# A change to a kernel

A Trainium2 kernel in raw Bass. Each change is traced through the code before it is run; then its result is given, and at the end why.

## The inputs

From the reference program:

~~~python
kernel_name = 'mk_metaformer_d1_conv_nchw128_r2_3658d8'
~~~

The reference program's inputs, by name, type and shape:

~~~text
x: float32 [16, 64, 56, 56]
L0_conv_qkv_w: float32 [64, 192]
L0_conv_qkv_b: float32 [192]
L0_conv_lepe_w: float32 [64, 1, 3, 3]
L0_conv_wo_w: float32 [64, 64]
L0_conv_wo_b: float32 [64]
L0_ffn_sigma: float32 [16]
L0_ffn_phi: float32 [2048, 16]
L0_ffn_M_u: float32 [4, 3, 64, 64]
L0_ffn_M_phi_plus: float32 [4, 16, 64, 64]
L0_ffn_M_phi_minus: float32 [4, 16, 64, 64]
L0_ffn_log_weights: float32 [4]
L0_ffn_gumbel: float32 [4]
~~~

## The kernel

This version passes the check below. Parts that the changes do not touch are left out, as marked.

~~~python
from contextlib import ExitStack
import concourse.bass as bass
from concourse import mybir
F32 = mybir.dt.float32
BF16 = mybir.dt.bfloat16
I32 = mybir.dt.int32
U32 = mybir.dt.uint32
ALU = mybir.AluOpType
ACT = mybir.ActivationFunctionType
AX = mybir.AxisListType
C = 64
SIDE = 56
TOKENS = SIDE * SIDE
NWIN = 7
WINDOWS = NWIN * NWIN
WS = SIDE // NWIN
PX = WS * WS
ROW = NWIN * PX
# ... lines 19 to 29 left out
MCUT = 4
# ... lines 31 to 35 left out
NA, NB = 49, 64
AL = 32
PAIRS = AL // 2
# ... lines 39 to 41 left out
BRANCHES = 4
# ... lines 43 to 58 left out
def at(n, size=1):
    return bass.ds(value_of(n), size)
def attention(nc, x, qkv_w, qkv_b, lepe_w, wo_w, wo_b, mats, x2_dram, u_dram):
# ... lines 62 to 65 left out
    with ExitStack() as ctx:
        def sb(name, shape, dt=F32):
            return ctx.enter_context(nc.sbuf_tensor(name, shape, dt))
        def sem(name):
            return ctx.enter_context(nc.semaphore(name))
        q_dram = nc.dram_tensor("q_dram", (duos, NWIN, 4, len(TERMS), HD * HP, ROW), BF16).ap()
        k_dram = nc.dram_tensor("k_dram", (duos, 4, len(TERMS), HD * HP, TOKENS), BF16).ap()
# ... lines 73 to 91 left out
        XP = sb("XP", [128, TOKENS])
# ... lines 93 to 95 left out
        VH = sb("VH", [128, WS + 2, PAD])
# ... lines 97 to 117 left out
        Kexp = [sb(f"Kexp{b}", [QROWS, HP, TOKENS], BF16) for b in range(2)]
# ... lines 119 to 126 left out
        MT = [sb(f"MT{part}", [NMAX, 2, PX], BF16) for part in range(2)]
# ... lines 128 to 138 left out
        ps = ctx.enter_context(nc.psum_tensor("ps", [128, 8, 512], F32))
# ... lines 140 to 224 left out
        block = ctx.enter_context(nc.Block())
# ... lines 226 to 232 left out
        def hold(eng, name, s, value):
            if not isinstance(value, int) or value > 0:
                eng.wait_ge(s, value_of(value))
                eng.sem_inc(gate[name], 1)
        def bodies(eng, body):
            body(0, True, False)
            with eng.Fori(1, duos - 1) as d:
# ... lines 240 to 248 left out
        def _(sp):
# ... lines 250 to 276 left out
            def store_q(e, i):
                hold(sp, "sp", q_part2, e * NWIN + i + 1)
                for n, (part, _) in enumerate(TERMS):
                    sp.dma_start(q_dram[at(e), i, :, n].rearrange("a b c x -> (a b) c x"), Pq[:, part, :])\
                        .then_inc(q_stored, 16)
            def store_k(e, i):
                hold(sp, "sp", k_part2, e * NWIN + i + 1)
                for n, (_, part) in enumerate(TERMS):
                    sp.dma_start(k_dram[at(e), :, n, :, i * ROW:i * ROW + ROW].rearrange("a b c x -> (a b) c x"),
                                 Pk[:, part, :]).then_inc(k_stored, 16)
# ... lines 287 to 336 left out
            def store_x2(d, i):
# ... lines 338 to 340 left out
                sp.dma_start(x2_dram[at(d * (2 * C), 2 * C), i * ROW:i * ROW + ROW],
# ... lines 342 to 368 left out
            def slot(d, u, first, last):
# ... lines 370 to 374 left out
                load = late(d, u, first)
# ... lines 376 to 396 left out
                if load is not None:
                    store_x2(*load)
# ... lines 399 to 444 left out
        def _(pool):
# ... lines 446 to 462 left out
            def fetch_k(u, w):
                pool.load(regs, idxrow[0:1, u // NWIN, bass.ds((u % NWIN * NWIN + w) * TOPK, TOPK)])
            def gather_k(u, w):
                b = u // NWIN
                src = Kexp[b][:, :, :].bitcast(I32)
                dst = Ksel[u % 2][:, :, :, :, :].bitcast(I32)
                win = [pool.snap(r, min_val=0, max_val=WINDOWS - 1) for r in regs]
                for k in range(TOPK):
                    nc.gpsimd.tensor_copy(dst[:, w, :, k, :], src[:, :, bass.ds(win[k] * (PX // 2), PX // 2)])\
                        .then_inc(k_gathered, 1)
            def split_max(g, u, part):
                m, done = u % 2, g * 8 + 4 * part
                cols = slice(0, MCUT) if part == 0 else slice(MCUT, NWIN)
                whole, rest = Mx[m][:, :, cols], Mr[:, :, cols]
                hold(pool, "pool", max_done, g * 14 + (2 * MCUT if part == 0 else 14))
# ... lines 478 to 495 left out
            def slot(d, u, first, last):
                g = d * UNITS + u
                e = d + 1
                load = late(d, u, first)
                for w in range(NWIN):
# ... lines 501 to 516 left out
                    if w == 4 and load is not None:
                        square2(load[0] * NWIN + load[1], e * NWIN + (0 if last else min(u, LAST) + 1))
# ... lines 519 to 525 left out
        def _(act):
# ... lines 527 to 530 left out
            for m in range(2):
                half = slice(C * m, C * m + C)
                for k, out in enumerate((wq, wk)):
# ... lines 534 to 574 left out
            def fetch_v(u, w):
                act.load(regs, idxrow[0:1, u // NWIN, bass.ds((u % NWIN * NWIN + w) * TOPK, TOPK)])
            def gather_v(g, u, w):
# ... lines 578 to 580 left out
                for k in range(TOPK):
                    half = slice(PX * (k % 2), PX * (k % 2) + PX)
                    nc.scalar.activation(Vsel[par][half, w, k // 2], Vpx[b][half, bass.ds(win[k], 1)],
# ... lines 584 to 625 left out
            def slot(d, u, first, last):
                g = d * UNITS + u
                e = d + 1
                load = late(d, u, first)
# ... lines 630 to 632 left out
                for w in range(NWIN):
# ... lines 634 to 643 left out
                    if w == 6 and load is not None:
                        inv_std2(load[0] * NWIN + load[1])
# ... lines 646 to 663 left out
                    if w == 5 and load is not None:
                        log_var2(load[0] * NWIN + load[1])
# ... lines 666 to 697 left out
        def _(dve):
# ... lines 699 to 707 left out
            for k, out in enumerate((bq, bk)):
# ... lines 709 to 720 left out
            def pool_windows(t, i):
                hold(dve, "dve", xn_ready, t + 1)
                nc.vector.tensor_reduce(xm[:, i * NWIN:i * NWIN + NWIN], Xn[:, :].rearrange("c (w x) -> c w x", w=NWIN),
                                        AX.X, ALU.add).then_inc(xm_ready, 1)
            def rest_q(t):
                hold(dve, "dve", q_part0, t + 1)
                nc.vector.scalar_tensor_tensor(out=Rq[:, :], in0=misc, scalar=bq[:, 0:1], in1=Pq[:, 0, :],
                                               op0=ALU.add, op1=ALU.subtract).then_inc(q_res, 1)
# ... lines 729 to 731 left out
            def rest_k(t):
                hold(dve, "dve", k_part0, t + 1)
                nc.vector.scalar_tensor_tensor(out=Rk[:, :], in0=misc, scalar=bk[:, 0:1], in1=Pk[:, 0, :],
                                               op0=ALU.add, op1=ALU.subtract).then_inc(k_res, 1)
# ... lines 736 to 738 left out
            def keep_vt(t, sub):
# ... lines 740 to 743 left out
                nc.vector.tensor_tensor(Vt[:, :, w0 * HEADS:(w0 + nw) * HEADS, 0:HD],
                                        ps[0:PX, MISC, 0:nw * 128].rearrange("q (m w e) -> q m w e", m=2, e=HD),
                                        bvt[:, :, 0:nw * HEADS, :], ALU.add).then_inc(vt_sb, 1)
# ... lines 747 to 749 left out
            def window_qk(e):
                hold(dve, "dve", win_ready, e + 1)
                nc.vector.tensor_scalar(qw[:, :], ps[:, MISC, 0:WINDOWS], bq[:, 0:1], None, ALU.add).then_inc(win_sb, 1)
                nc.vector.tensor_scalar(kw[:, :], ps[:, MISC, C:C + WINDOWS], bk[:, 0:1], None, ALU.add).then_inc(win_sb, 1)
# ... lines 754 to 765 left out
            def tap(t, i, k):
                src = VH[:, k // 3:k // 3 + WS, k % 3:k % 3 + SIDE]
                out = Lp[:, :].rearrange("c (y x) -> c y x", y=WS)
                if k == 0:
# ... lines 770 to 773 left out
                    nc.vector.tensor_scalar(out, src, taps[:, 0:1], None, ALU.mult).then_inc(tap_done, 1)
                else:
                    hold(dve, "dve", tap_done, t * 9 + k)
                    nc.vector.scalar_tensor_tensor(out=out, in0=src, scalar=taps[:, k:k + 1], in1=out,
                                                   op0=ALU.mult, op1=ALU.add).then_inc(tap_done, 1)
            def add_conv(t):
                hold(dve, "dve", conv_ready, t + 1)
                hold(dve, "dve", xc_loaded, t * 16 + 16)
                nc.vector.scalar_tensor_tensor(out=XC[:, :], in0=misc, scalar=wob[:, 0:1], in1=XC[:, :],
                                               op0=ALU.add, op1=ALU.add).then_inc(conv_added, 1)
# ... lines 784 to 788 left out
            def copy_max(g, part):
                hold(dve, "dve", mt_ready, g * 2 + part + 1)
                nc.vector.tensor_copy(MT[part][:].rearrange("r h x -> r (h x)"),
# ... lines 792 to 799 left out
            def add(d, u, g):
# ... lines 801 to 804 left out
                part = XP[rows, i * ROW:i * ROW + ROW].rearrange("c (y w x) -> c w y x", y=WS, w=NWIN)
                nc.vector.tensor_tensor(part, part, ps[rows, MISC, 0:ROW].rearrange("c (w y x) -> c w y x", y=WS, w=NWIN),
                                        ALU.add).then_inc(proj_added, 1)
# ... lines 808 to 844 left out
            def slot(d, u, first, last):
                g = d * UNITS + u
                e = d + 1
                load = late(d, u, first)
# ... lines 849 to 854 left out
                for w in range(NWIN):
# ... lines 856 to 882 left out
                    if w == 6 and prev:
                        add(d if u > 0 else d - 1, (u - 1) % UNITS, g - 1)
# ... lines 885 to 892 left out
                    if w == 3 and load is not None:
                        centre2(load[0] * NWIN + load[1], load[1])
# ... lines 895 to 904 left out
                    if w == 6 and load is not None:
                        scale2(load[0] * NWIN + load[1])
# ... lines 907 to 919 left out
            add(duos - 1, UNITS - 1, g)
# ... lines 921 to 923 left out
        def _(pe):
# ... lines 925 to 1003 left out
            def transpose_max(g, u, part, n):
                hold(pe, "pe", m_split, g * 8 + 4 * part + 4)
# ... lines 1006 to 1008 left out
            def scores_t(g, u, w):
                k = (u * NWIN + w) % 2
                part = 0 if w < MCUT else 1
                if w in (0, MCUT):
                    hold(pe, "pe", mt_copied, g * 2 + part + 1)
                hold(pe, "pe", exp_done, g * NWIN + w - 1)
                for c in range(2):
                    for p in range(HP):
# ... lines 1017 to 1019 left out
                        last = mm(out, each[:, p * NWIN + w:p * NWIN + w + 1].broadcast_to([NMAX, 128]),
                                  MT[part][:].rearrange("r h x -> r (h x)"), start=False, stop=True)
# ... lines 1022 to 1064 left out
            def slot(d, u, first, last):
                g = d * UNITS + u
                e = d + 1
                load = late(d, u, first)
# ... lines 1069 to 1082 left out
                for w in range(NWIN):
# ... lines 1084 to 1096 left out
                    if w == 3 and load is not None:
                        late_t = load[0] * NWIN + load[1]
                        mean2(late_t, load[1], load[0] * UNITS + NWIN + load[1], *empty)
                        empty = (cen2_ready, late_t + 1)
                    if w == 5 and load is not None:
# ... lines 1102 to 1153 left out
def mixer(nc, u_dram, x2_dram, sigma, phi, m_u, m_plus, m_minus, log_weights, gumbel,
          dft, fwd, inv, idft, inmask, outmask, out_dram):
    n_img = u_dram.shape[0]
    COLS = n_img * C
    RA = 2 * AL
    s1_dram = nc.dram_tensor("s1_dram", (n_img, 2, AL, NB, C), F32).ap()
    sp_dram = nc.dram_tensor("sp_dram", (2, AL, NB, KAP), F32).ap()
    z_dram = nc.dram_tensor("z_dram", (AL, n_img, 4, 2, 16 * C), F32).ap()
    y1_dram = nc.dram_tensor("y1_dram", (n_img // 2, 2, AL, NB, 2 * C), F32).ap()
    with ExitStack() as outer:
        def sem(name):
            return outer.enter_context(nc.semaphore(name))
        gate = {e: sem(f"mgate_{e}") for e in ("pe", "act", "dve", "pool", "sp")}
        def hold(eng, name, s, value):
            eng.wait_ge(s, value)
            eng.sem_inc(gate[name], 1)
        def in_two(n):
            return slice(0, n // 16 * 16), slice(n // 16 * 16, n)
        def tensor(ctx, name, shape, dt=F32):
            return ctx.enter_context(nc.sbuf_tensor(name, shape, dt))
        ps = outer.enter_context(nc.psum_tensor("mps", [128, 8, 512], F32))
        E2 = tensor(outer, "E2", [2 * RA, BRANCHES - 1, 2 * NA])
        filters = outer.enter_context(ExitStack())
        Mbd = tensor(filters, "Mbd", [128, C, 2, C])
        with ExitStack() as ctx:
            raw = tensor(ctx, "raw", [128, BRANCHES, C * C])
            D1 = tensor(ctx, "D1", [2 * NA, 2 * RA])
            D4 = tensor(ctx, "D4", [2 * NA, BRANCHES, 2 * RA])
            Ei = tensor(ctx, "Ei", [2 * RA, NA])
# ... lines 1183 to 1190 left out
            step = tensor(ctx, "step", [128, BRANCHES])
# ... lines 1192 to 1194 left out
            inm = tensor(ctx, "inm", [2 * NA, BRANCHES, 4])
            inms = tensor(ctx, "inms", [2 * NA, 4])
            outm = tensor(ctx, "outm", [2 * RA, BRANCHES, 4 * NA])
            outs = tensor(ctx, "outs", [2 * RA, 4 * NA])
# ... lines 1199 to 1201 left out
            pht = tensor(ctx, "pht", [NA, NB, KPHI])
            U = [tensor(ctx, f"U{k}", [2 * NA, C, NB]) for k in range(2)]
            S1 = [tensor(ctx, f"S1{k}", [2 * RA, NB, C]) for k in range(2)]
            fil = S1[0][0:NA].rearrange("a c d -> a (c d)")[:, 0:KAP * NB].rearrange("a (k c) -> a k c", k=KAP)
            Sp = S1[1][0:RA].rearrange("r c d -> r (c d)")[:, 0:NB * KAP].rearrange("r (c k) -> r c k", k=KAP)
# ... lines 1207 to 1222 left out
            block = ctx.enter_context(nc.Block())
            N_WS = 11
            @block.sync
            def _(sp):
# ... lines 1227 to 1229 left out
                sp.dma_start(pht[0:32], phi.rearrange("(a c) k -> a c k", c=NB)).then_inc(ws_loaded, 16)
                sp.dma_start(outm[:].rearrange("r i x -> r (i x)"), outmask.partition_broadcast(2 * RA)).then_inc(ws_loaded, 16)
                sp.wait_ge(cleared, 1)
                for j in range(2):
                    sp.dma_start(D1[NA * j:NA * j + NA, RA * j:RA * j + RA], dft).then_inc(ws_loaded, 16)
                    sp.dma_start(Ei[RA * j:RA * j + RA, :], idft).then_inc(ws_loaded, 16)
                    sp.dma_start(inm[NA * j:NA * j + NA], inmask).then_inc(ws_loaded, 16)
# ... lines 1237 to 1241 left out
                def load(k, p):
                    hold(sp, "sp", s1_mm, p * 8 + 8)
                    src = u_dram[bass.ds(p * 2, 2)].rearrange("j a c b -> (j a) (c b)")
                    for rows in in_two(2 * NA):
                        sp.dma_start(U[k][rows].rearrange("a c b -> a (c b)"), src[rows]).then_inc(u_in[k], 16)
                def store(k, p):
                    hold(sp, "sp", s1_act, p * 4 + 8)
                    hold(sp, "sp", s1_dve, p * 4 + 8)
                    sp.dma_start(s1_dram[bass.ds(p * 2, 2)].rearrange("j r a c d -> (j r a) (c d)"),
                                 S1[k][:].rearrange("r c d -> r (c d)")).then_inc(s1_stored[k], 16)
                load(0, 0)
                load(1, 1)
# ... lines 1254 to 1256 left out
                with sp.Fori(0, n_img // 4 - 1) as q:
                    for k in range(2):
                        load(k, q * 2 + (k + 2))
                        store(k, q * 2 + k)
                store(0, n_img // 2 - 2)
                store(1, n_img // 2 - 1)
# ... lines 1263 to 1272 left out
            def _(act):
# ... lines 1274 to 1279 left out
                for n in range(5):
                    k0, nk = 8 * n, min(8, KAP - 8 * n)
                    act.wait_ge(phi_mm, n + 1)
                    nc.scalar.activation(Sp[:, :, k0:k0 + nk].rearrange("r c k -> r k c"),
                                         ps[0:RA, n, 0:nk * NB].rearrange("r (k c) -> r k c", k=nk),
# ... lines 1285 to 1297 left out
                with act.Fori(0, n_img // 4) as q:
# ... lines 1299 to 1301 left out
            def _(dve):
# ... lines 1303 to 1307 left out
                for i in range(BRANCHES):
                    nc.vector.memset(step[:, i:i + 1], float(i))
# ... lines 1310 to 1316 left out
                step_done(nc.vector.tensor_tensor(gum[:, :], gum[:, :], z8[:, 0:4], ALU.add))
# ... lines 1318 to 1320 left out
                step_done(nc.vector.tensor_reduce(tot[:, :], ex[:, :], AX.X, ALU.add))
# ... lines 1322 to 1327 left out
                step_done(nc.vector.tensor_scalar(one[:, :], step[:, :], idf[:, 0:1], None, ALU.is_equal))
                step_done(nc.vector.tensor_tensor(dif[:, :], one[:, :], z8[:, 0:4], ALU.subtract))
                step_done(nc.vector.tensor_tensor(wgt[:, :], dif[:, :], z8[:, 0:4], ALU.add))
# ... lines 1331 to 1341 left out
                for src, dst in ((inm, inms), (outm, outs)):
                    p = dst.shape[0]
                    step_done(nc.vector.tensor_scalar(dst[:, :], src[:, 0, :], one[0:p, 0:1], None, ALU.mult))
                    for i in range(1, BRANCHES):
                        step_done(nc.vector.scalar_tensor_tensor(out=dst[:, :], in0=src[:, i, :], scalar=one[0:p, i:i + 1],
                                                                 in1=dst[:, :], op0=ALU.mult, op1=ALU.add))
                for cls in range(4):
                    nc.vector.tensor_scalar(D4[:, cls, :], D1[:, :], inms[:, cls:cls + 1], None, ALU.mult)
                for cls in range(3):
                    for h, mask in enumerate((cls, 3)):
                        rows = slice(RA * h, RA * h + RA)
                        last = nc.vector.tensor_tensor(E2[rows, cls, NA * h:NA * h + NA], Ei[rows, :],
                                                       outs[rows, mask * NA:mask * NA + NA], ALU.mult)
                last.then_inc(mats_ready, 1)
                def choose(h, i):
                    rows = slice(C * h, C * h + KAP)
                    dst = Mbd[rows, :, h, :].rearrange("p e d -> p d e")
                    if i == 0:
                        step_done(nc.vector.tensor_scalar(dst, raw[rows, 0, :].rearrange("p (d e) -> p d e", e=C), wgt[rows, 0:1], None, ALU.mult))
                    else:
                        step_done(nc.vector.scalar_tensor_tensor(out=dst, in0=raw[rows, i, :].rearrange("p (d e) -> p d e", e=C), scalar=wgt[rows, i:i + 1],
                                                                 in1=dst, op0=ALU.mult, op1=ALU.add))
                def evacuate(k, q):
                    p = q * 2 + k
                    for m in range(1, 8, 2):
                        cls, d0, nd = CUTS[m]
                        c0, w = CLASSES[cls]
                        hold(dve, "dve", s1_mm, p * 8 + (m + 17))
                        if m == 1:
                            hold(dve, "dve", s1_stored[k], q * 16 + 16)
                        nc.vector.tensor_copy(S1[k][:, c0:c0 + w, d0:d0 + nd].rearrange("r c d -> r d c"),
                                              ps[:, m, :].rearrange("r (d c) -> r d c", c=w)).then_inc(s1_dve, 1)
                dve.wait_ge(phi_stored, 16)
                dve.wait_ge(m_loaded, 16 * 6)
                for q in range(2):
                    for n in range(4):
                        if n % 2 == 0:
                            evacuate(n // 2, q)
                        choose(q, n)
                with dve.Fori(2, n_img // 4) as q:
                    for k in range(2):
                        evacuate(k, q)
            @block.tensor
            def _(pe):
                mm = nc.tensor.matmul
                pe.wait_ge(fil_step, 1)
                for n in range(5):
                    k0, nk = 8 * n, min(8, KAP - 8 * n)
                    mm(ps[0:RA, n, 0:nk * NB], D1[0:NA, 0:RA], fil[:, k0:k0 + nk, :].rearrange("a k c -> a (k c)"),
                       start=True, stop=True).then_inc(phi_mm, 1)
                pe.wait_ge(phi_sb, 5)
                pe.wait_ge(mats_ready, 1)
                with pe.Fori(0, n_img // 4) as q:
                    for k in range(2):
                        p = q * 2 + k
                        hold(pe, "pe", u_in[k], q * 32 + 32)
                        for m, (cls, d0, nd) in enumerate(CUTS):
                            c0, w = CLASSES[cls]
# ... lines 1400 to 1405 stand in the diff
            Iv = tensor(ctx, "Iv", [128, 2, 2 * NB])
            Sf = tensor(ctx, "Sf", [128, 2, KAP])
            Sin = tensor(ctx, "Sin", [128, 2, COLS])
            Gs = tensor(ctx, "Gs", [128, 2, NB, C])
            Uh = [tensor(ctx, f"Uh{k}", [128, n_img, 2, NB]) for k in range(2)]
            Vh = tensor(ctx, "Vh", [128, 2, NB])
            Zs = [tensor(ctx, f"Zs{k}", [128, 2, 8 * C]) for k in range(2)]
            Zr = [tensor(ctx, f"Zr{k}", [128, n_img, C]) for k in range(2)]
            Ys = [tensor(ctx, f"Ys{k}", [128, COLS]) for k in range(2)]
            nil = tensor(ctx, "mnil", [1, 16])
            in_loaded = sem("in_loaded")
            sf_loaded = sem("sf_loaded")
            iv_loaded = sem("iv_loaded")
            v_mm = sem("v_mm")
            v_sb = sem("v_sb")
            g_mm = sem("g_mm")
            g_act = sem("g_act")
            g_dve = sem("g_dve")
            uh_mm = sem("uh_mm")
            uh_act = sem("uh_act")
            uh_dve = sem("uh_dve")
            z_mm = sem("z_mm")
            z_act = sem("z_act")
            z_dve = sem("z_dve")
            z_stored = [sem(f"z_stored{k}") for k in range(2)]
            z_loaded = [sem(f"z_loaded{k}") for k in range(2)]
            i_mm = sem("i_mm")
            i_act = sem("i_act")
            i_dve = sem("i_dve")
            y_stored = [sem(f"y_stored{k}") for k in range(2)]
            b_init = sem("b_init")
            block = ctx.enter_context(nc.Block())
            Z_BANK, I_BANK = 4, 6
            @block.sync
            def _(sp):
                def load_in(p):
                    for r in range(2):
                        half = slice(NB * r, NB * r + NB)
                        for k in range(2):
                            sp.dma_start(Sin[half, k, :].rearrange("c (b d) -> c b d", d=C),
                                         s1_dram[:, r, bass.ds(p * 2 + k, 1)].rearrange("b a c d -> (a c) b d"))\
                                .then_inc(in_loaded, 16)
                    sp.dma_start(Fw[:], fwd[:, bass.ds(p * 2, 2), 0:4 * NB]).then_inc(in_loaded, 16)
                def load_sf(p):
                    for r in range(2):
                        half = slice(NB * r, NB * r + NB)
                        sp.dma_start(Sf[half], sp_dram[r].rearrange("a c k -> c a k")[:, bass.ds(p * 2, 2), :])\
                            .then_inc(sf_loaded, 16)
                    sp.dma_start(Fv[:], fwd[:, bass.ds(p * 2, 2), 4 * NB:6 * NB]).then_inc(sf_loaded, 16)
                def load_inverse(p):
                    sp.dma_start(Iv[:], inv[:, bass.ds(p * 2, 2), :]).then_inc(iv_loaded, 16)
                def store_inverse(p):
                    for k in range(2):
                        hold(sp, "sp", i_act, p * 2 + (k + 2))
                        hold(sp, "sp", i_dve, p * 2 + (k + 2))
                        for r in range(2):
                            half = slice(NB * r, NB * r + NB)
                            sp.dma_start(y1_dram[:, r, bass.ds(p * 2 + k, 1)].rearrange("q a c x -> (a c) q x"),
                                         Ys[k][half, :].rearrange("c (q x) -> c q x", x=2 * C)).then_inc(y_stored[k], 16)
                def turn(p):
                    for k in range(2):
                        hold(sp, "sp", z_act, p * 2 + (k + 2))
                        hold(sp, "sp", z_dve, p * 2 + (k + 2))
                        for q in range(4):
                            sp.dma_start(z_dram.rearrange("a b q v x -> q a b v x")[q][bass.ds(p * 2 + k, 1)]
                                         .rearrange("a b v x -> (a b) v x"),
                                         Zs[k][32 * q:32 * q + 2 * n_img].rearrange("b j x -> b (j x)")).then_inc(z_stored[k], 16)
                    for k in range(2):
                        hold(sp, "sp", z_stored[k], p * 64 + 80)
                        hold(sp, "sp", i_mm, p * 4 + 4)
                        sp.dma_start(Zr[k][:, :, :], z_dram[bass.ds(p * 2 + k, 1)]
                                     .rearrange("a b q v (j e) -> (a q v j) b e", e=C)).then_inc(z_loaded[k], 16)
                sp.wait_ge(b_init, 1)
                load_sf(0)
                load_in(0)
                load_inverse(0)
                sp.wait_ge(v_mm, 1)
                load_sf(1)
                sp.wait_ge(uh_mm, 8)
                load_in(1)
                turn(0)
                def step(p, last):
                    if not last:
                        hold(sp, "sp", v_mm, p + 1)
                        load_sf(p + 1)
                    store_inverse(p - 1)
                    load_inverse(p)
                    if not last:
# ... lines 1494 to 1500 stand in the diff
                for k in range(2):
                    sp.wait_ge(y_stored[k], PAIRS * 32 + 16)
            def copy_g(eng, name, copy, s, odd, p):
                hold(eng, name, z_mm, p * 4 + 1)
                for n in range(odd, 16, 2):
                    hold(eng, name, g_mm, p * 16 + (n + 1))
                    copy(Gs[:, :, :, 4 * n:4 * n + 4].rearrange("p a b e -> p (a b) e"),
                         ps[:, n % 4, :].rearrange("p (e x) -> p x e", e=4)).then_inc(s, 1)
            def copy_uh(eng, name, copy, s, odd, p):
                for n in range(odd, 8, 2):
                    hold(eng, name, uh_mm, p * 8 + (n + 1))
                    copy(Uh[n // 4][:, n % 4 * 4:n % 4 * 4 + 4].rearrange("p b v x -> p (b v x)"), ps[:, n % 4, :]).then_inc(s, 1)
            def copy_z(eng, name, copy, s, odd, p):
                for t in range(odd, 4, 2):
                    if t < 2:
                        hold(eng, name, z_stored[0], p * 64 + 16)
                    else:
                        hold(eng, name, z_stored[1], p * 64 + 16)
                    hold(eng, name, z_mm, p * 4 + (t + 2))
                    copy(Zs[t // 2][:, t % 2, :], ps[:, Z_BANK + odd, :]).then_inc(s, 1)
            def copy_inverse(eng, name, copy, s, odd, p):
                for k in range(2):
                    hold(eng, name, i_mm, p * 4 + (2 * k + odd + 5))
                    hold(eng, name, y_stored[k], p * 32 + 16)
                    copy(Ys[k][:, 512 * odd:512 * odd + 512], ps[:, I_BANK + odd, :]).then_inc(s, 1)
            @block.scalar
            def _(act):
                def copy(out, in_):
                    return nc.scalar.activation(out, in_, ACT.Copy)
                act.wait_ge(b_init, 1)
                def step(p, first):
                    hold(act, "act", v_mm, p + 1)
                    copy(Vh[0:KAP].rearrange("k a x -> k (a x)"), ps[0:KAP, I_BANK, 0:128]).then_inc(v_sb, 1)
                    copy_g(act, "act", copy, g_act, 0, p)
                    if not first:
                        copy_inverse(act, "act", copy, i_act, 0, p - 1)
                    copy_uh(act, "act", copy, uh_act, 0, p)
                    copy_z(act, "act", copy, z_act, 0, p)
                step(0, True)
                with act.Fori(1, PAIRS) as p:
                    step(p, False)
                copy_inverse(act, "act", copy, i_act, 0, PAIRS - 1)
            @block.vector
            def _(dve):
                copy = nc.vector.tensor_copy
                nc.vector.memset(ps[:, Z_BANK:Z_BANK + 2, :], 0.0)
                nc.vector.memset(Vh[:], 0.0)
                for n, (s, credit) in enumerate([(g_act, 2), (g_dve, 2), (z_mm, 1), (z_act, 1), (z_dve, 1), (i_mm, 4),
                                                 (i_act, 1), (i_dve, 1), (z_stored[0], 16), (z_stored[1], 16),
                                                 (y_stored[0], 16), (y_stored[1], 16), (b_init, 1)]):
                    nc.vector.memset(nil[:, n:n + 1], 0.0).then_inc(s, credit)
                def step(p, first):
                    hold(dve, "dve", v_mm, p + 1)
                    copy(Vh[C:C + KAP].rearrange("k a x -> k (a x)"), ps[C:C + KAP, I_BANK, 0:128]).then_inc(v_sb, 1)
                    copy_g(dve, "dve", copy, g_dve, 1, p)
                    if not first:
                        copy_inverse(dve, "dve", copy, i_dve, 1, p - 1)
                    copy_uh(dve, "dve", copy, uh_dve, 1, p)
                    copy_z(dve, "dve", copy, z_dve, 1, p)
                dve.wait_ge(b_init, 1)
                step(0, True)
                with dve.Fori(1, PAIRS) as p:
                    step(p, False)
                copy_inverse(dve, "dve", copy, i_dve, 1, PAIRS - 1)
            @block.tensor
            def _(pe):
# ... lines 1567 to 1569 left out
                    hold(pe, "pe", iv_loaded, p * 16 + 16)
                    for k in range(2):
                        hold(pe, "pe", z_loaded[k], p * 16 + 16)
                        for h in range(2):
                            hold(pe, "pe", i_dve if h else i_act, p * 2 + (k + 1))
                            mm(ps[:, I_BANK + h, :], Iv[:, k, :], Zr[k][:, 8 * h:8 * h + 8, :].rearrange("x b e -> x (b e)"),
                               start=True, stop=True).then_inc(i_mm, 1)
                def step(p, first):
                    hold(pe, "pe", sf_loaded, p * 48 + 48)
                    if not first:
                        hold(pe, "pe", i_act, p * 2 - 1)
                    for k in range(2):
                        mm(ps[0:KAP, I_BANK, NB * k:NB * k + NB], Sf[:, k, :], Fv[:, k, 0:NB], start=True, stop=True)
                        last = mm(ps[C:C + KAP, I_BANK, NB * k:NB * k + NB], Sf[:, k, :], Fv[:, k, NB:2 * NB],
                                  start=True, stop=True)
                    last.then_inc(v_mm, 1)
                    hold(pe, "pe", v_sb, p * 2 + 2)
                    for n in range(16):
                        hold(pe, "pe", g_dve if n % 2 else g_act, p * 8 + (n // 2 + 1))
                        for e in range(4):
                            last = mm(ps[:, n % 4, 128 * e:128 * e + 128],
                                      Mbd[:, 4 * n + e].rearrange("k h d -> k (h d)"),
                                      Vh[:].rearrange("k a x -> k (a x)"), start=True, stop=True)
                        last.then_inc(g_mm, 1)
                    if not first:
                        inverse(p - 1)
                    hold(pe, "pe", g_act, p * 8 + 10)
                    hold(pe, "pe", g_dve, p * 8 + 10)
                    hold(pe, "pe", in_loaded, p * 80 + 80)
                    for n in range(8):
                        k, bank = n // 4, n % 4
                        if k == 1:
                            hold(pe, "pe", uh_dve if n % 2 else uh_act, p * 4 + (bank // 2 + 1))
                        for b in range(4 * bank, 4 * bank + 4):
                            col = (b % 4) * 128
                            mm(ps[0:C, bank, col:col + 128], Sin[:, k, b * C:b * C + C], Fw[:, k, 0:2 * NB],
                               start=True, stop=True)
                            last = mm(ps[C:2 * C, bank, col:col + 128], Sin[:, k, b * C:b * C + C], Fw[:, k, 2 * NB:4 * NB],
                                      start=True, stop=True)
                        last.then_inc(uh_mm, 1)
                    for k in range(2):
                        hold(pe, "pe", uh_act, p * 4 + (2 * k + 2))
                        hold(pe, "pe", uh_dve, p * 4 + (2 * k + 2))
                        for jj in range(2):
                            t = 2 * k + jj
                            hold(pe, "pe", z_dve if t % 2 else z_act, p * 2 + (t // 2 + 1))
                            for j in range(8):
                                for q in range(4):
                                    be = 16 * q + 8 * jj + j
                                    last = mm(ps[32 * q:32 * q + 2 * n_img, Z_BANK + t % 2, C * j:C * j + C],
                                              Uh[k][:, :, :, be].rearrange("p b v -> p (b v)"), Gs[:, k, be, :],
                                              start=True, stop=True)
                            last.then_inc(z_mm, 1)
                step(0, True)
# ... lines 1624 to 1642 stand in the diff
                return [n for n, (c0, w) in enumerate(CLASSES) if c0 <= c < c0 + w][0]
# ... lines 1644 to 1687 stand in the diff
                with pe.Fori(0, PAIR_IMGS // 2) as q:
                    for k in range(2):
                        p = q * 2 + k
                        hold(pe, "pe", y_in[k], q * 32 + 32)
                        for m in range(GROUPS):
                            hold(pe, "pe", c_dve, p * GROUPS + (m + 1))
                            for n in range(GC):
                                c = GC * m + n
                                last = nc.tensor.matmul(ps[:, m, 2 * NA * n:2 * NA * n + 2 * NA], Y1[k][:, c, :],
                                                        E2[:, class_of(c), :], start=True, stop=True)
                            last.then_inc(c_mm, 1)
def dft_mats():
    import numpy as np
    al = np.arange(AL)
    a, c, be = np.arange(NB), np.arange(NB), np.arange(NB)
    turn = (-1.0) ** a
    t1 = 2 * np.pi * ((a[:NA, None] * al[None, :]) % NB) / NB
    co, si = np.cos(t1), -np.sin(t1)
    si[:, 0] = turn[:NA]
    dft = np.concatenate([co, si], 1)
    weight = np.where(al == 0, 1.0, 2.0) / NF
    idft = np.concatenate([co * weight, si * weight], 1).T
    f = al[None, :, None] + NB * be[None, None, :]
    f = np.where(al[None, :, None] == 0, np.where(be < 32, 64 * be, 32 + 64 * (be - 32)), f)
    t2 = 2 * np.pi * ((c[:, None, None] * f) % NF) / NF
    re, im = np.cos(t2), -np.sin(t2)
    up = np.stack([re, im, -im, re, re, im], 2)
    lo = np.stack([-im, re, -re, -im, -im, re], 2)
    lo[:, 0, :, :32], lo[:, 0, :, 32:] = 0.0, up[:, 0, :, 32:]
    up[:, 0, :, 32:] = 0.0
    up[:, 0, :, 0] = np.stack([np.ones(NB), np.zeros(NB), np.zeros(NB), turn, np.ones(NB), turn], 1)
    fwd = np.concatenate([up, lo], 0).reshape(2 * NB, AL, 6 * NB)
    ce, se = np.cos(t2), np.sin(t2)
    inv = np.empty((NB, 2, AL, 2, NB))
    inv[:, 0, :, 0], inv[:, 1, :, 0] = ce.transpose(2, 1, 0), -se.transpose(2, 1, 0)
    inv[:, 0, :, 1], inv[:, 1, :, 1] = se.transpose(2, 1, 0), ce.transpose(2, 1, 0)
    half = 2.0 * inv[:, :, 0, 0]
    half[0, 0], half[0, 1] = 1.0, turn
    inv[:, :, 0] = 0.0
    inv[:32, :, 0, 0], inv[32:, :, 0, 1] = half[:32], half[32:]
    cut = TOKENS // 2 ** np.arange(BRANCHES)
    first = np.array([c0 for c0, _ in CLASSES])
    inside = NB * a[:NA, None, None] + first[None, None, :] < cut[None, :, None]
    inmask = inside
    outmask = inside.transpose(1, 2, 0).reshape(-1)
    return [np.ascontiguousarray(m, np.float32) for m in (dft, fwd, inv.reshape(4, 16, 2, AL, 2 * NB).transpose(0, 2, 1, 3, 4).reshape(2 * NB, AL, 2 * NB), idft, inmask, outmask)]
def const_mats():
    import numpy as np
    mats = np.zeros((3, 128, 128), np.float32)
    for m in range(2):
        mats[0, C * m:C * m + C, C * m:C * m + C] = 1.0 / C
    mats[1] = np.eye(128, dtype=np.float32)
    for part in range(3):
        mats[2, HP * NWIN * part:HP * NWIN * (part + 1), 0:HP * NWIN] = -np.eye(HP * NWIN)
# ... lines 1742 to 1745 left out
def kernel(**inputs):
# ... lines 1747 to 1752 left out
    def given(name, array):
        arrays[name] = np.ascontiguousarray(array)
        return nc.dram_tensor(name, arrays[name].shape, _mybir.dt.from_np(arrays[name].dtype),
# ... lines 1756 to 1758 left out
    dfts = [given(f"dft_mats{n}", m) for n, m in enumerate(dft_mats())]
    out = nc.dram_tensor("out0", x.shape, F32, kind="ExternalOutput").ap()
    rows = x.shape[0] * C
    x2_dram = nc.dram_tensor("x2_dram", (rows, TOKENS), F32).ap()
    u_dram = nc.dram_tensor("u_dram", (x.shape[0], NA, C, NB), F32).ap()
    attention(nc, x, qkv_w, qkv_b, lepe_w, wo_w, wo_b, mats, x2_dram, u_dram)
    mixer(nc, u_dram, x2_dram, *ffn, *dfts, out.rearrange("n c h w -> (n c) (h w)"))
    result = _run(nc, [arrays], core_ids=[0])
    return result.results[0]["out0"]
~~~

## The check

Each version is built for the chip and then run in the instruction-level simulator with its race detector on. The run must end, and the outputs must be finite and agree with the reference within bounds. A version can fail by a data race, a semaphore race, a deadlock, NaN or inf, wrong values, a read of memory that it has not written, or a refusal by the build. The simulator fills memory that was never written with NaN and refuses most reads of bytes that still belong to an earlier tile.

## Change 1, to the kernel above

~~~diff
--- before.py
+++ after.py
@@ -1400,6 +1400,10 @@
                             hold(pe, "pe", s1_dve if m % 2 else s1_act, p * 4 + (m // 2 + 1))
                             mm(ps[:, m, :], D4[:, cls, :], U[k][:, d0:d0 + nd, c0:c0 + w],
                                start=True, stop=True).then_inc(s1_mm, 1)
+        EARLY = 6
+        resid = outer.enter_context(ExitStack())
+        Xr = [tensor(resid, f"Xr{p}", [2 * C, TOKENS]) for p in range(EARLY)]
+        x_in = sem("x_in")
         with ExitStack() as ctx:
             Fw = tensor(ctx, "Fw", [128, 2, 4 * NB])
             Fv = tensor(ctx, "Fv", [128, 2, 2 * NB])
@@ -1494,7 +1498,10 @@
                         hold(sp, "sp", uh_mm, p * 8 + 8)
                         load_in(p + 1)
                     turn(p)
-                with sp.Fori(1, PAIRS - 1) as p:
+                for p in range(1, EARLY + 1):
+                    step(p, False)
+                    sp.dma_start(Xr[p - 1][:, :], x2_dram[(p - 1) * 2 * C:p * 2 * C, :]).then_inc(x_in, 16)
+                with sp.Fori(EARLY + 1, PAIRS - 1) as p:
                     step(p, False)
                 step(PAIRS - 1, True)
                 store_inverse(PAIRS - 1)
@@ -1624,19 +1631,17 @@
                 with pe.Fori(1, PAIRS) as p:
                     step(p, False)
                 inverse(PAIRS - 1)
-        filters.close()
         with ExitStack() as ctx:
             PAIR_IMGS = n_img // 2
             GC = 4
             GROUPS = NB // 2 // GC
             Y1 = [tensor(ctx, f"Y1{k}", [2 * RA, NB // 2, 2 * C]) for k in range(2)]
-            Xr = [tensor(ctx, f"Xr{k}", [2 * C, TOKENS]) for k in range(2)]
+            Xr.extend([tensor(ctx, f"Xr{p}", [2 * C, TOKENS]) for p in range(EARLY, PAIR_IMGS)])
             nil = tensor(ctx, "nil2", [1, 5])
             y_in = [sem(f"y_in{k}") for k in range(2)]
-            x_in = [sem(f"x_in{k}") for k in range(2)]
             c_mm = sem("c_mm")
             c_dve = sem("c_dve")
-            c_stored = [sem(f"c_stored{k}") for k in range(2)]
+            c_stored = sem("c_stored")
             c_init = sem("c_init")
             block = ctx.enter_context(nc.Block())
             def class_of(c):
@@ -1644,44 +1649,36 @@
             @block.sync
             def _(sp):
                 sp.wait_ge(c_init, 1)
-                def load(k, q):
-                    p = q * 2 + k
-                    hold(sp, "sp", c_mm, p * GROUPS + GROUPS)
-                    src = y1_dram[bass.ds(p, 1)].rearrange("q r a c x -> (q r a) (c x)")
+                def load(p):
+                    if p > 1:
+                        sp.wait_ge(c_mm, p * GROUPS + GROUPS)
+                    src = y1_dram[p:p + 1].rearrange("q r a c x -> (q r a) (c x)")
                     for h in range(2):
-                        sp.dma_start(Y1[k][RA * h:RA * h + RA].rearrange("r c x -> r (c x)"),
-                                     src[:, h * NB * C:(h + 1) * NB * C]).then_inc(y_in[k], 16)
-                    hold(sp, "sp", c_stored[k], q * 16 + 16)
-                    sp.dma_start(Xr[k][:, :], x2_dram[bass.ds(p * 2 * C, 2 * C), :]).then_inc(x_in[k], 16)
-                def store(k, q):
-                    p = q * 2 + k
-                    hold(sp, "sp", c_dve, p * GROUPS + 2 * GROUPS)
-                    sp.dma_start(out_dram[bass.ds(p * 2 * C, 2 * C), :], Xr[k][:, :]).then_inc(c_stored[k], 16)
-                load(0, 0)
-                with sp.Fori(0, PAIR_IMGS // 2 - 1) as q:
-                    load(1, q)
-                    store(0, q)
-                    load(0, q + 1)
-                    store(1, q)
-                load(1, PAIR_IMGS // 2 - 1)
-                store(0, PAIR_IMGS // 2 - 1)
-                store(1, PAIR_IMGS // 2 - 1)
-                for k in range(2):
-                    sp.wait_ge(c_stored[k], PAIR_IMGS // 2 * 16 + 16)
+                        sp.dma_start(Y1[p % 2][RA * h:RA * h + RA].rearrange("r c x -> r (c x)"),
+                                     src[:, h * NB * C:(h + 1) * NB * C]).then_inc(y_in[p % 2], 16)
+                    if p >= EARLY:
+                        sp.dma_start(Xr[p][:, :], x2_dram[p * 2 * C:(p + 1) * 2 * C, :]).then_inc(x_in, 16)
+                def store(p):
+                    sp.wait_ge(c_dve, p * GROUPS + 2 * GROUPS)
+                    sp.dma_start(out_dram[p * 2 * C:(p + 1) * 2 * C, :], Xr[p][:, :]).then_inc(c_stored, 16)
+                load(0)
+                for p in range(PAIR_IMGS):
+                    if p + 1 < PAIR_IMGS:
+                        load(p + 1)
+                    store(p)
+                sp.wait_ge(c_stored, PAIR_IMGS * 16)
             @block.vector
             def _(dve):
-                for n, (s, credit) in enumerate([(c_mm, 2 * GROUPS), (c_dve, GROUPS), (c_stored[0], 16), (c_stored[1], 16)]):
+                for n, (s, credit) in enumerate([(c_mm, 2 * GROUPS), (c_dve, GROUPS)]):
                     nc.vector.memset(nil[:, n:n + 1], 0.0).then_inc(s, credit)
                 nc.vector.memset(nil[:, 4:5], 0.0).then_inc(c_init, 1)
-                with dve.Fori(0, PAIR_IMGS // 2) as q:
-                    for k in range(2):
-                        p = q * 2 + k
-                        hold(dve, "dve", x_in[k], q * 16 + 16)
-                        for m in range(GROUPS):
-                            part = Xr[k][:].rearrange("e (a h c) -> e a h c", h=2, c=NB // 2)[:, :, :, GC * m:GC * m + GC]
-                            hold(dve, "dve", c_mm, p * GROUPS + (2 * GROUPS + m + 1))
-                            nc.vector.tensor_tensor(part, ps[:, m, 0:GC * 2 * NA].rearrange("e (c h a) -> e a h c", c=GC, h=2), part,
-                                                    ALU.add).then_inc(c_dve, 1)
+                for p in range(PAIR_IMGS):
+                    dve.wait_ge(x_in, 16 * p + 16)
+                    for m in range(GROUPS):
+                        part = Xr[p][:].rearrange("e (a h c) -> e a h c", h=2, c=NB // 2)[:, :, :, GC * m:GC * m + GC]
+                        dve.wait_ge(c_mm, p * GROUPS + (2 * GROUPS + m + 1))
+                        nc.vector.tensor_tensor(part, ps[:, m, 0:GC * 2 * NA].rearrange("e (c h a) -> e a h c", c=GC, h=2), part,
+                                                ALU.add).then_inc(c_dve, 1)
             @block.tensor
             def _(pe):
                 pe.wait_ge(c_init, 1)
~~~

### Trace

1. The diff, hunk by hunk.
 - After the first mixer block: `EARLY = 6`, stack `resid`, `Xr[0..5]` of `[2 * C, TOKENS]` F32, one semaphore `x_in`.
 - SP of the second block: trips 1 to 6 unrolled, each followed by a load of `Xr[p - 1]` from `x2_dram`, incrementing `x_in` by 16. `Fori` now starts at 7.
 - `filters.close()` is removed, so `Mbd` stays allocated.
 - Third block: `Xr` is extended to `PAIR_IMGS`; the `x_in[k]` pair goes; `c_stored` becomes one semaphore.
 - SP loads and stores are unrolled. Waits on `c_stored[k]` before a load go, and so does the `c_mm` wait for p = 0 and 1.
 - DVE: two credits removed, loop unrolled, wait becomes `dve.wait_ge(x_in, 16 * p + 16)`.

2. Sizes. `copy_inverse` writes `Ys` columns 0:512 and 512:1024, so COLS = 1024 = n_img * 64 and n_img = 16. PAIR_IMGS = 8, PAIRS = 16, GROUPS = 32 / 4 = 8. One `Xr` takes 3136 * 4 = 12544 bytes per partition.

3. Does the second block still fit?
 - E2 1176, Mbd 32768, six Xr 75264: 109208.
 - Fw 2048, Fv 1024, Iv 1024, Sf at most 320 (five groups of at most 8 give KAP ≤ 40): 113624.
 - Sin 8192, Gs 32768, Uh 16384, Vh 512: 171480.
 - Zs 8192, Zr 8192, Ys 8192, mnil 64: 196120.

 The Trainium skill's SBUF page gives about 208 KiB usable, 212992 bytes. About 16 KB remains. The third block holds 1176 + 32768 + 75264 + Y1 32768 + two Xr 25088 + nil 20 = 167084. Space closes.

4. Does the stack order hold? `filters` was entered on `outer` first, `resid` later. `outer` closes `resid` before `filters`, and the `ctx` of the second and of the third block close inside both. `x_in` comes from `sem`, which enters on `outer`, so it lives in both blocks with its count kept. Names `Xr0` to `Xr7` are distinct.

5. SP trips in the second block. The unrolled part covers p = 1..6, `Fori(7, 15)` covers 7..14, then `step(15, True)`. Every p from 1 to 15 runs once. With p = 1, `store_inverse(0)` and `load_inverse(1)` get plain integers, as `turn(0)` already did. The early loads read rows 0:128 up to 640:768 of the 1024 rows in `x2_dram`, into `Xr[0]` to `Xr[5]`. Attention writes those rows in `store_x2`; its closing waits are left out. The operands are legal: 128 partitions, same dtype, contiguous rows.

6. Can an early load overwrite live data of the second block? `Xr[0..5]` are allocated before `Fw` and stay open, so they share nothing with it. They may overlie first-block tensors. That block's final store waits lie in lines left out, and this step cannot go further there.

7. `c_mm` waits in the third block. Credit is 16. `load(0)` and `load(1)` write fresh `Y1[0]` and `Y1[1]`, so no wait is needed; the old thresholds 8 and 16 were met by the credit. `load(2)` waits for 24 = 16 + 8, which is PE finished with pair 0. `load(7)` waits for 64 = 16 + 48, which is pair 5 done, the previous user of `Y1[1]`. This closes.

8. `y_in`. Each pair adds 32 to `y_in[p % 2]`, and PE waits q * 32 + 32. Loads of p + 2 are issued only after PE finished p, which had waited for the full 32. No mixing.

9. `c_dve` and PSUM. Credit 8. PE at p, m waits p * 8 + m + 1; p = 0 needs 1..8, from the credit, and p = 1, m = 0 needs 9, after DVE's first add. `store(0)` waits for 16 = 8 + 8 and `store(7)` for 72 = 8 + 64. DVE at p, m waits `c_mm` 8p + 17 + m, the matching matmul. Bank m is handed over properly.

10. `c_stored`. No `Xr` slot is reused now, so the removed reuse waits have nothing to protect. The one wait is for 8 * 16 = 128, the full sum of eight stores. No subset can meet it.

11. `x_in`. Increments: six early loads of 16, then `load(6)` and `load(7)`, total 128. Waits on it: only DVE's, at 16, 32, 48, and so on to 128. Does 16 identify `Xr[0]`? SP issues the loads of `Xr[0]` to `Xr[5]`, and no line waits on `x_in` between any two of them. The waits inside `step` concern `v_mm`, `i_act`, `z_stored` and others, none of which is `x_in`. Nor is the closing `sp.wait_ge(y_stored[k], ...)` on `x_in`. Issue is ordered; completion, by issue alone, is not. The Trainium skill's DMA page says completion is not FIFO per issuing engine, and that two DMAs in flight on one semaphore can fill the count for each other. So `x_in >= 16` does not by itself identify `Xr[0]`.

12. Might the block boundary rescue the early six? No printed line waits for `x_in` there, and what the builder adds at a block's end is not shown. The question can be tested without it, on pairs 6 and 7:
 - SP issues `load(6)` in trip p = 5, with its `Xr[6]` transfer on `x_in`.
 - `store(5)` waits for `c_dve` 56, pair 5 added, which needs only `x_in` 96.
 - In trip p = 6, `load(7)` waits for `c_mm` 64, pair 5 multiplied. That is already true.
 - SP then issues `Xr[7]` on `x_in`.

 No step waits for `Xr[6]` to land. DVE's wait for 112 = 96 + 16 can be met by increments of the `Xr[7]` transfer mixed with those of `Xr[6]`. The fault stands even if the first six had been drained.

13. Does another wait cover `Xr[6]` for DVE? PE's `y_in` wait for pair 6 covers the `Y1` loads but not the `Xr[6]` load, which SP issues after them, and `c_mm` follows from it. Nothing orders the `Xr[6]` transfer before DVE's add except `x_in`. The previous form had `x_in[0]` and `x_in[1]`, with the next load on each held until the store of the former one; one increment group was outstanding per semaphore. `sf_loaded` and `in_loaded` in the second block are likewise refilled only after their consumer reports.

14. Weighing. Space, stack order, loop counts, `Y1` reuse, PSUM banks and stores all close. The shared `x_in` with intermediate thresholds is left, with the late transfers unordered against each other. The arithmetic would give right values if transfers finished in issue order, and no cycle of waits appears, so wrong values or a hang are less likely. The first report forecast is on the semaphore: a wait at 16p + 16 that different increments can meet. The data race on `Xr[p]` is its consequence and ranks second.

Verdict before the run: it fails with a semaphore race (chance of passing: 17 in 100).

### Result

The version failed with a semaphore race.

~~~text
SemaphoreRace: DVE (I-57010) waits for semaphore $215 x_in >= 112, which can be met by SP (I-56890) (incremented it to 112) and also by SP (I-56896) (incremented it to 128): on hardware the wait may pass after either.
~~~

## Trying a fix

Step 12 found it: SP (I-56890) is `load(6)`, SP (I-56896) is `load(7)`, and both raise `x_in` while DVE waits for 112. Wait for the early 96 whole, and give each late load its own semaphore.

~~~diff
--- before.py
+++ after.py
@@ -1642,4 +1642,5 @@
             c_mm = sem("c_mm")
             c_dve = sem("c_dve")
+            x_late = [sem(f"x_late{p}") for p in range(EARLY, PAIR_IMGS)]
             c_stored = sem("c_stored")
             c_init = sem("c_init")
@@ -1658,5 +1659,5 @@
                                      src[:, h * NB * C:(h + 1) * NB * C]).then_inc(y_in[p % 2], 16)
                     if p >= EARLY:
-                        sp.dma_start(Xr[p][:, :], x2_dram[p * 2 * C:(p + 1) * 2 * C, :]).then_inc(x_in, 16)
+                        sp.dma_start(Xr[p][:, :], x2_dram[p * 2 * C:(p + 1) * 2 * C, :]).then_inc(x_late[p - EARLY], 16)
                 def store(p):
                     sp.wait_ge(c_dve, p * GROUPS + 2 * GROUPS)
@@ -1674,5 +1675,8 @@
                 nc.vector.memset(nil[:, 4:5], 0.0).then_inc(c_init, 1)
                 for p in range(PAIR_IMGS):
-                    dve.wait_ge(x_in, 16 * p + 16)
+                    if p < EARLY:
+                        dve.wait_ge(x_in, 16 * EARLY)
+                    else:
+                        dve.wait_ge(x_late[p - EARLY], 16)
                     for m in range(GROUPS):
                         part = Xr[p][:].rearrange("e (a h c) -> e a h c", h=2, c=NB // 2)[:, :, :, GC * m:GC * m + GC]
~~~

The six early loads now sum to exactly 96, so no subset meets the wait. Each late semaphore receives one increment of 16 and is waited on at 16. The counts close without a cycle. Two semaphores are added, which brings the total back to the number before the change, and no SBUF is added. The remaining risk is a hidden second fault, likely where `Xr` overlies first-block tensors. Chance of passing: 86 in 100.

The patched version passed the check.

The patched version passed, so the wait at 112 is settled; it was not run on a chip. The patch cures the fault and keeps the early loads. Pair 0's add now waits for all six of them; whether that gives up an overlap depends on what the end of the second block adds, which is not printed. The runs do not show that the early thresholds needed mending: DVE comes to the waits at 16 to 96 before the one at 112, and the report names the latter. The printed lines show no other place to mend.

## Why change 1 failed

The rule is in the Trainium skill's DMA page: completion is not FIFO per issuing engine, and two DMAs in flight on one semaphore can fill each other's count. Before the change, `x_in[k]` was raised again only after the hold on `c_stored[k]`, which followed the adds that had waited for the former load. A chip would be exposed: the DVE add could read stale bytes of `Xr[6]`.

The trace in hindsight. Step 12 decided it: it followed the two late loads to a wait that both can help to meet.

Step 11's doubt on `x_in >= 16` was not borne out by the run: DVE comes to the waits at 16 to 96 before the one at 112, and the report concerns the later threshold. The patched version does not have that doubt, since it waits for all 96. Step 6, on first-block memory under `Xr[0..5]`, and step 5, on attention's closing waits, rested on left-out lines. The patched version keeps those early loads and the same tensors, so its pass closes both doubts, and the space sum of step 3, for the simulator and build.

To carry over. When per-buffer load semaphores are merged into one and the waits between loads are dropped, check at each intermediate threshold whether a later load can already be in flight. Wait for the full sum of all loads issued, give each load in flight its own semaphore, or hold the next load on a semaphore until the wait for the former one has passed.
